# A change to a kernel

A Trainium2 kernel in raw Bass for eight cores. Each change is traced through the code before it is run; then its result is given, and at the end why.

## The inputs

The reference program's inputs, by name, type and shape, before any split over the cores:

~~~text
x: float32 [128, 32, 512]
itok_B_0_15: int32 [128]
itok_B_3_7: int32 [128]
itok_B_2_6: int32 [128]
itok_B_0_7: int32 [128]
itok_B_2182_4065: int32 [128]
_lenS: int32 [128]
L0_cond_weights: float32 [16, 32, 32]
L1_cond_A: float32 [8, 512, 16]
L1_cond_B: float32 [8, 16, 512]
L2_cond_W_gate: float32 [1376, 512]
L2_cond_W_up: float32 [1376, 512]
L2_cond_W_down: float32 [512, 1376]
L2_cond_A_gate: float32 [1, 16, 16, 512]
L2_cond_B_gate: float32 [1, 16, 1376, 16]
L2_cond_A_up: float32 [1, 16, 16, 512]
L2_cond_B_up: float32 [1, 16, 1376, 16]
L2_cond_A_down: float32 [1, 16, 16, 1376]
L2_cond_B_down: float32 [1, 16, 512, 16]
L3_cond_W_sess: float32 [8, 32, 64]
L3_cond_b_sess: float32 [8, 64]
L3_cond_W2: float32 [64, 32]
L3_cond_b2: float32 [32]
~~~

## The kernel

This version passes the check below. Parts that the changes do not touch are left out, as marked.

~~~python
import numpy as np
import concourse.bass as bass
import concourse.mybir as mybir
F32, R32, I32 = mybir.dt.float32, mybir.dt.float32r, mybir.dt.int32
ALU, ACT = mybir.AluOpType, mybir.ActivationFunctionType
CORES = 8
BATCH, CH, T = 128, 32, 512
P = 128
NB = BATCH // CORES
NT = NB * CH
G = NT // P
GB = P // CH
Q = 2
QB = NB // Q
QT = NT // Q
KH = T // P
F = 1376
FC = -(-F // P)
RK = 16
NA0, NA1, NA2, NS = 16, 8, 16, 8
HID, SRC = 64, 32
SIDE = P // 2
SCALE2 = 0.5
EARLY = 4
FIRST = 2
BA = FIRST * 2 * P
B0 = EARLY * 2 * P
B1 = 2 * F - B0 + T
DEFER = 5
NOW = FC - DEFER
PARTS = [(g, 0, T) for g in range(G - 1)] + [(G - 1, 0, T // 2), (G - 1, T // 2, T // 2)]
LATE = len(PARTS) - 1
DVE_LOW = (2, 3)
WRAW, WRING, BRING, DRAW, DRING, ARING = 3, 2, 3, 3, 5, 6
WARM = 7
ADRAW = 3
POOL_PICK = (1, 3)
AW = 32
AS = NB * RK // AW
AU = (FC + 1) // 2
AD_FROM, AD_OVER = 2, 2
RANK_LAG = 3
B3_AT = 3
I_C0, I_C3, I_C2, I_C1, I_LEN, I_SEQ, I_S, I_P3, I_P2, I_PD, I_CD = 0, 4, 12, 14, 30, 38, 42, 43, 44, 45, 46
I_KIND = I_CD + AS
NI = I_KIND + NA0
K_CH, K_AD, K_BLOCK, K_ROWS = 0, 1, 2, 2 + GB
NK = K_ROWS + P // RK
KINDS = NA0 + 1
def width(c):
    return min(P, F - c * P)
def build_program():
    from contextlib import ExitStack
    nc = bass.Bass("TRN2", target_bir_lowering=False)
    def given(name, shape, dt=F32):
        return nc.dram_tensor(name, shape, dt, kind="ExternalInput").ap()
# ... lines 57 to 72 left out
    out = nc.dram_tensor("out", [NT, T], F32, kind="ExternalOutput").ap()
    ctx = ExitStack()
    with ctx:
        def sb(name, shape, dt):
            return ctx.enter_context(nc.sbuf_tensor(name, shape, dt))
        def sem(name):
            return ctx.enter_context(nc.semaphore(name))
        def sems(name, n):
            return [sem(f"{name}{i}") for i in range(n)]
        def f(ap):
            return ap.bitcast(F32)
        def at(place):
            here = [place]
            def alloc(name, shape, dt):
                n = 4
                for s in shape[1:]:
                    n *= s
                t = nc.alloc_sbuf_tensor_at(name, shape, dt, offset=here[0])
                here[0] += -(-n // 32) * 32
                return t
            return alloc
# ... lines 94 to 98 left out
        chosen1 = sb("chosen1", [P, NB], F32)
        live = sb("live", [P, 2 * G], F32)
        seqf = sb("seqf", [P, G], F32)
        steps = sb("steps", [P, T], F32)
        w3whole = sb("w3whole", [P, 2, P], F32)
        b3raw, b3col = sb("b3raw", [NB, P], F32), sb("b3col", [P, 2 * G], F32)
        b2col = sb("b2col", [P, 1], F32)
        w2raw, w2h, w2l = sb("w2raw", [P, 3 * HID], F32), sb("w2h", [P, 3 * HID], R32), sb("w2l", [P, 3 * HID], R32)
        kc = idt[:, NI:NI + NK].bitcast(F32)
        mask8 = sb("mask8", [P, P // RK * CH], F32)
        at_x = nc.sbuf_base
        xth, xtl = sb("xth", [P, KH, NT], R32), sb("xtl", [P, KH, NT], R32)
        place = at(at_x)
        tmask = place("tmask", [P, G, T], F32)
        kept = place("kept", [P, T // 2], F32)
        x3f = place("x3f", [P, G - 1, T], F32)
        tm = sb("tm", [P, NT], F32)
        t1h, t1l = sb("t1h", [P, NT], R32), sb("t1l", [P, NT], R32)
        td = t1h
        tgu_h, tgu_l = sb("tgu_h", [P, 2, NT], R32), sb("tgu_l", [P, 2, NT], R32)
        adh = sb("adh", [P, FC, Q * P], R32)
        at_adl = nc.sbuf_base
        adl = sb("adl", [P, FC, Q * P], R32)
        adt = at(at_adl)("adt", [P, FC, Q * P], F32)
        at_bt0 = nc.sbuf_base
        btraw0 = sb("btraw0", [P, Q, B0], F32)
        place = at(at_bt0)
        w3h, w3l = place("w3h", [P, 2 * G, P], R32), place("w3l", [P, 2 * G, P], R32)
        sil, actf = sb("sil", [P, 2, NT], F32), sb("actf", [P, 2, NT], F32)
        wdraw = sb("wdraw", [P, DRAW, T], F32)
        at_l1 = nc.sbuf_base
        b1raw, b1h, b1l = sb("b1raw", [P, KH * P], F32), sb("b1h", [P, KH * P], R32), sb("b1l", [P, KH * P], R32)
        a1raw, a1h, a1l = sb("a1raw", [P, T], F32), sb("a1h", [P, T], R32), sb("a1l", [P, T], R32)
        place = at(at_l1)
        w3raw, bdl = place("w3raw", [P, 2 * G, P], F32), place("bdl", [P, G, T], R32)
        at_w0 = nc.sbuf_base
        bdh = sb("bdh", [P, G, T], R32)
        place = at(at_w0)
        w0raw, w0i = place("w0raw", [P, CH, KINDS], F32), place("w0i", [P, G, P], F32)
        chosen0, w0sel = place("chosen0", [P, G, KINDS], F32), place("w0sel", [P, G, CH], F32)
        at_bt1 = nc.sbuf_base
        btraw1 = sb("btraw1", [P, Q, B1], F32)
# ... lines 141 to 144 left out
        xraw = at(at_act)("xraw", [P, G, T], F32)
        place = at(at_act)
        x2full = place("x2full", [P, KH, NT], F32)
        tgm = place("tgm", [P, 2, NT], F32)
        adraw = at(at_act + ADRAW * 2 * NT * 4)("adraw", [P, AS, FC * AW], F32)
        w0pick = at(at_act + ADRAW * 2 * NT * 4)("w0pick", [P, G, CH, KINDS], F32)
# ... lines 151 to 155 left out
        wgraw = sb("wgraw", [P, WRAW, 2 * KH * P], F32)
        wgh, wgl = sb("wgh", [P, WRING, 2 * KH * P], R32), sb("wgl", [P, WRING, 2 * KH * P], R32)
        bth, btl = sb("bth", [P, BRING, Q, 2 * P], R32), sb("btl", [P, BRING, Q, 2 * P], R32)
        place = at(at_wgu)
        x3s = place("x3s", [P, 2, 2, T], R32)
        graw = place("graw", [P, 2, 2, T], F32)
        gh, gl = place("gh", [P, 2, 2, T], R32), place("gl", [P, 2, 2, T], R32)
        fo = place("fo", [P, G, T], F32)
        x3whole = place("x3whole", [P, T // 2], F32)
        xp = ctx.enter_context(nc.psum_tensor("xp", [P, G, T], F32))
        turn = [ctx.enter_context(nc.psum_tensor(f"turn{i}", [P, 512], F32)) for i in range(3)]
        rank = ctx.enter_context(nc.psum_tensor("rank", [P, 512], F32))
        def x3_sums(n):
            g, a, w = PARTS[n]
            return xp[:, 0, 0:w] if n == LATE else xp[:, g, a:a + w]
        def x3_kept(n):
            return x3f[:, n, :] if n < G - 1 else x3_sums(n)
        def steps_of(n):
            _, a, w = PARTS[n]
            return slice(a, a + w)
        def hidden(n, h):
            if n < G - 1:
                return [[turn[0], turn[1]], [turn[2], rank]][n % 2][h][:]
            w = PARTS[n][2]
            return (rank if n == LATE else turn[2])[:, h * w:(h + 1) * w]
        def mlp_out(n):
            if n < G - 1:
                return hidden(n, 0)
            return x3_sums(n)
        def second_low(n):
            return (s_gl_dve, DVE_LOW.index(n) + 1) if n in DVE_LOW else (s_gl[1], n + 1 - len([i for i in DVE_LOW if i < n]))
        def before(n):
            return min(n - 2, 1)
        d_ids, d_small = sem("d_ids"), sem("d_small")
        d_x, d_w0 = sems("d_x", Q), sem("d_w0")
        d_b1, d_a1 = sem("d_b1"), sem("d_a1")
        d_agu = sems("d_agu", Q)
        d_ad, d_bta, d_bt0, d_bt1, d_w3, d_b3 = (sem(f"d_{n}") for n in ("ad", "bta", "bt0", "bt1", "w3", "b3"))
        d_wgu, d_wd = sems("d_wgu", WRAW), sems("d_wd", DRAW)
        d_out = sems("d_out", 2)
        s_warm, s_idx, s_cols, s_steps = sem("s_warm"), sem("s_idx"), sem("s_cols"), sem("s_steps")
        s_apart, s_ident = sem("s_apart"), sem("s_ident")
        s_chosen0, s_summed = sem("s_chosen0"), sem("s_summed")
        s_pick_pool, s_pick_dve = sem("s_pick_pool"), sem("s_pick_dve")
# ... lines 200 to 211 left out
        s_tdm, s_tdh, s_tdl = sem("s_tdm"), sem("s_tdh"), sem("s_tdl")
        s_w3h, s_w3l, s_w2h, s_w2l, s_b3t, s_b3c = (sem(f"s_{n}") for n in ("w3h", "w3l", "w2h", "w2l", "b3t", "b3c"))
        s_x3, s_x3h, s_x3l, s_hid, s_gelu = (sem(f"s_{n}") for n in ("x3", "x3h", "x3l", "hid", "gelu"))
        s_x3f = sem("s_x3f")
        s_x3whole, s_w3whole = sem("s_x3whole"), sem("s_w3whole")
        s_with_b2, s_under = sem("s_with_b2"), sem("s_under")
        s_kept, s_moved = sem("s_kept"), sem("s_moved")
        s_gh, s_gl = sems("s_gh", 2), sems("s_gl", 2)
        s_gl_dve = sem("s_gl_dve")
        s_o, s_tmask, s_f1, s_f2, s_f2_last = sem("s_o"), sem("s_tmask"), sem("s_f1"), sem("s_f2"), sem("s_f2_last")
        TURNS = ([("t1", 1), ("agu", 0), ("agu", 1), ("agu", 2), ("agu", 3)]
                 + [(n, c) for c in range(B3_AT + 1) for n in ("gate", "up")]
                 + [("b3", 0)] + [(n, c) for c in range(B3_AT + 1, FC) for n in ("gate", "up")])
        def bank(what):
            return turn[TURNS.index(what) % 3]
        def bank_free(eng, what):
            i = TURNS.index(what)
            if i < 3:
                return
            n, u = TURNS[i - 3]
            eng.wait_ge({"t1": s_t1m, "agu": s_agt, "b3": s_b3c, "gate": s_sil, "up": s_mul}[n], u + 1)
        def side(odd):
            return slice(odd * SIDE, (odd + 1) * SIDE)
        def tokens(ap, odd):
            return ap.rearrange("p (q o n) -> p q o n", o=2, n=P)[:, :, odd, :]
        def half(ap, q):
            return ap[:, :, q * QT:(q + 1) * QT]
        def xp_half(q):
            return xp[:, 2 * q:2 * q + 2, :].rearrange("p b (k n) -> p (b k) n", k=2)
        def t1_bank(q):
            return bank(("t1", q)) if q else rank
        def cols(q):
            return slice(q * QT, (q + 1) * QT)
        def wgu_cols(c):
            return slice(2 * KH * P * c, 2 * KH * P * c + 2 * KH * width(c))
        def raw_b(c):
            m = 2 * width(c)
            return btraw0[:, :, 2 * P * c:2 * P * c + m] if c < EARLY else btraw1[:, :, 2 * P * c - B0:2 * P * c - B0 + m]
        def ad_chunks(u):
            return 2 * u, min(FC, 2 * u + 2)
        def ad_at(c):
            turn_of = c - AD_FROM
            return range(AU * turn_of // AD_OVER, AU * (turn_of + 1) // AD_OVER) if 0 <= turn_of < AD_OVER else range(0)
        def ad_piece(ap, u):
            a, z = ad_chunks(u)
            return ap[:, a:z, :]
        def b_arrived(eng, c):
            eng.wait_ge(d_bta if c < FIRST else d_bt0 if c < EARLY else d_bt1, 16 * Q)
        def pick_w0(engine, g):
            return engine.tensor_tensor(w0pick[:, g], w0raw[:], chosen0[:, g, :].unsqueeze(1).broadcast_to([P, CH, KINDS]), ALU.mult)
        block = ctx.enter_context(nc.Block())
        @block.sync
        def _(sp):
            def load_x(q):
                sp.dma_start(xraw[:, 2 * q:2 * q + 2, :].rearrange("p g t -> p (g t)"),
                             x[:, 2 * q * T:(2 * q + 2) * T]).then_inc(d_x[q], 16)
            sp.dma_start(w0raw[:].rearrange("p d k -> p (d k)"), w0t).then_inc(d_w0, 16)
            load_x(0)
            load_x(1)
            sp.dma_start(b1raw[:], b1t).then_inc(d_b1, 16)
            sp.dma_start(a1raw[:], a1t).then_inc(d_a1, 16)
            def load_wgu(c):
                if c >= WRAW:
                    sp.wait_ge(s_wgl, c - WRAW + 1)
                sp.dma_start(wgraw[:, c % WRAW, 0:2 * KH * width(c)], wgu_t[:, wgu_cols(c)]).then_inc(d_wgu[c % WRAW], 16)
            def load_wd(c):
                if c >= DRAW:
                    sp.wait_ge(s_wdl, c - DRAW + 1)
                sp.dma_start(wdraw[0:width(c), c % DRAW, :], wd_t[c * P:c * P + width(c), :]).then_inc(d_wd[c % DRAW], 16)
            sp.wait_ge(d_agu[0], 16)
            load_wgu(0)
            sp.wait_ge(d_bta, 16 * Q)
            load_wgu(1)
            load_wd(0)
            for dst, src in ((w2raw, w2t), (b2col, b2t)):
                sp.dma_start(dst[:], src).then_inc(d_small, 16)
            for c in range(1, FC):
                if c + 1 < FC:
                    load_wgu(c + 1)
                load_wd(c)
            for n in (0, 1, 3, 2, LATE):
                g = PARTS[n][0]
                sp.wait_ge(*{n: (s_f2, n + 1) for n in range(G - 1)}.get(n, (s_f2_last, n - G + 2)))
                sp.dma_start(out[g * P:(g + 1) * P, steps_of(n)], fo[:, g, steps_of(n)]).then_inc(d_out[g % 2], 16)
            for i, done in enumerate(d_out):
                sp.wait_ge(done, 16 * len([g for g, _, _ in PARTS if g % 2 == i]))
        @block.gpsimd
        def _(pool):
            def gather(dst, table, idx, col, done, rows=P):
                nc.gpsimd.indirect_dma_start(
                    dst, None, table, bass.IndirectOffsetOnAxis(idx[0:rows, col:col + 1], 0)).then_inc(done, 16)
            nc.gpsimd.iota(apart[:], pattern=[[1, P]], base=0, channel_multiplier=-1,
                           allow_small_or_imprecise_dtypes=True).then_inc(s_apart, 1)
            nc.gpsimd.memset(tgm[:], 0.0).then_inc(s_zero, 1)
            nc.gpsimd.memset(w3whole[:], 0.0).then_inc(s_zero, 1)
            pool.wait_ge(d_w0, 16)
            pool.wait_ge(s_chosen0, 1)
            for g in POOL_PICK:
                pick_w0(nc.gpsimd, g).then_inc(s_pick_pool, 1)
            pool.wait_ge(s_idx, 1)
            pool.wait_ge(d_x[0], 16)
            for q in range(Q):
                gather(aguraw[:, q, :], agu_t, idx2, q, d_agu[q])
            def low(dst, src, high, s):
                nc.gpsimd.tensor_tensor(dst, src, f(high), ALU.subtract).then_inc(s, 1)
            def b_low(c):
                pool.wait_ge(s_bth, c + 1)
                m = 2 * width(c)
                low(btl[:, c % BRING, :, 0:m], raw_b(c), bth[:, c % BRING, :, 0:m], s_btl)
            def act_low(c):
                pool.wait_ge(s_acth, c + 1)
                m = width(c)
                low(actl[0:m, c % ARING, :], actf[0:m, c % 2, :], acth[0:m, c % ARING, :], s_actl)
            for q in range(Q):
                gather(btraw0[:, q, 0:BA], bta_t, idx2, q, d_bta)
            def ad_gathers(a, z):
                for b in range(a, z):
                    gather(adraw[:, b, :], ad_t, idxd, b, d_ad)
            pool.wait_ge(s_l1b, Q)
            for q in range(Q):
                gather(btraw0[:, q, BA:B0], bt0_t, idx2, q, d_bt0)
            pool.wait_ge(s_idx, 3)
            ad_gathers(0, 2)
            b_low(0)
            ad_gathers(2, 5)
            b_low(1)
            for c in range(FC):
# ... lines 339 to 343 left out
                if c == 1:
                    pool.wait_ge(s_l2a, 1)
                    for q in range(Q):
                        gather(btraw1[:, q, :], bt1_t, idx2, q, d_bt1)
                if c == 1:
                    gather(b3raw[:], b3t, idt[:, I_S:I_S + 1], 0, d_b3, rows=NB)
                if c in (2, 3):
                    for i in range(G * (c - 2), G * (c - 1)):
                        gather(w3raw[:, i, :], w3t, idx3, i, d_w3)
                if c == EARLY:
                    nc.gpsimd.iota(steps[:], pattern=[[1, T]], base=0, channel_multiplier=0,
                                   allow_small_or_imprecise_dtypes=True).then_inc(s_steps, 1)
                    pool.wait_ge(s_w2h, 1)
                    low(w2l[:], w2raw[:], w2h[:], s_w2l)
            def gelu_low(n):
                g, t = PARTS[n][0], steps_of(n)
                pool.wait_ge(s_gh[1], n + 1)
                if n >= 2:
                    pool.wait_ge(s_o, before(n) + 1)
                low(gl[:, g % 2, 1, t], graw[:, g % 2, 1, t], gh[:, g % 2, 1, t], second_low(n)[0])
            def residual(n):
                pool.wait_ge(s_f1, n + 1)
                nc.gpsimd.tensor_tensor(fo[:, n, :], x3_kept(n), fo[:, n, :], ALU.add).then_inc(s_f2, 1)
            gelu_low(0)
            gelu_low(1)
            residual(0)
            residual(1)
            pool.wait_ge(s_gl_dve, 2)
            residual(2)
        @block.scalar
        def _(act):
            def copy(dst, src, s):
                nc.scalar.activation(dst, src, ACT.Copy).then_inc(s, 1)
            def w_high(c):
                act.wait_ge(d_wgu[c % WRAW], 16 * (c // WRAW + 1))
                if c >= WRING:
                    act.wait_ge(s_up, c - WRING + 1)
                m = 2 * KH * width(c)
                copy(wgh[:, c % WRING, 0:m], wgraw[:, c % WRAW, 0:m], s_wgh)
            def b_high(c):
                b_arrived(act, c)
                if c >= BRING:
                    act.wait_ge(s_up, c - BRING + 1)
                m = 2 * width(c)
                copy(bth[:, c % BRING, :, 0:m], raw_b(c), s_bth)
            def wd_high(c):
                act.wait_ge(d_wd[c % DRAW], 16 * (c // DRAW + 1))
                if c == 0:
                    act.wait_ge(s_agut, G)
                if c >= DRING:
                    act.wait_ge(s_down, c - DRING + 1)
                copy(wdh[0:width(c), c % DRING, :], wdraw[0:width(c), c % DRAW, :], s_wdh)
            def silu(c):
                act.wait_ge(s_gate, c + 1)
                if c >= 2:
                    act.wait_ge(s_mul, c - 1)
                nc.scalar.activation(sil[0:width(c), c % 2, :], bank(("gate", c))[0:width(c), :], ACT.Silu).then_inc(s_sil, 1)
            def act_high(c):
                act.wait_ge(s_mul, c + 1)
                if c == ADRAW:
                    act.wait_ge(s_adt, AS)
                if c >= ARING:
                    act.wait_ge(s_down, c - ARING + 1)
                copy(acth[0:width(c), c % ARING, :], actf[0:width(c), c % 2, :], s_acth)
            def x1_high(q):
                act.wait_ge(s_l0, 2 * q + 2)
                copy(half(xth, q), xp_half(q), s_x1h)
            def t1_high(q):
                act.wait_ge(s_t1m, q + 1)
                copy(t1h[:, cols(q)], tm[:, cols(q)], s_t1h)
            def x2_high(q):
                act.wait_ge(s_l1b, q + 1)
                copy(half(xth, q), xp_half(q), s_x2h)
            def x2_full(q):
                act.wait_ge(s_l1b, q + 1)
                copy(half(x2full, q), xp_half(q), s_x2f)
            def agu_copy(i):
                act.wait_ge(s_agut, i + 1)
                copy(agt[:, i // 2, :, i % 2, :], bank(("agu", i))[:].rearrange("p (k n) -> p k n", n=SIDE), s_agt)
            def ad_high(u):
                if u == 0:
                    act.wait_ge(s_adt, AS)
                copy(ad_piece(adh, u), ad_piece(adt, u), s_adh)
            def tg_high(w):
                act.wait_ge(s_tgm, 2 * (w + 1))
                copy(tgu_h[:, w, :], tgm[:, w, :], s_tgh)
# ... lines 430 to 452 left out
            for c in range(FC):
# ... lines 454 to 461 left out
                if c == 2:
                    act.wait_ge(d_small, 32)
                    copy(w2h[:], w2raw[:], s_w2h)
                if c == B3_AT + 1:
# ... lines 466 to 476 left out
                if c == EARLY:
                    for odd in range(2):
                        for place_of in range(2):
                            copy(bdh[side(place_of), odd:G:2, :], btraw1[side(odd), :, B1 - T:B1], s_bdh)
                act_high(c)
            act.wait_ge(s_up, FC)
            act.wait_ge(s_down, NOW)
            copy(kept[:], xp[:, G - 1, steps_of(LATE)], s_kept)
            for odd in range(2):
                act.wait_ge(s_tdm, odd + 1)
                copy(tokens(td[side(odd)], odd), tokens(tm[side(odd)], odd), s_tdh)
            def x3_high(n):
                g, t, src = PARTS[n][0], steps_of(n), x3_sums(n)
                act.wait_ge(s_x3, n + 1)
                if n >= 2:
                    act.wait_ge(s_hid, 2 * before(n) + 2)
                copy(x3s[0:SIDE, g % 2, 0, t], src[0:SIDE], s_x3h)
                copy(x3s[SIDE:P, g % 2, 1, t], src[SIDE:P], s_x3h)
            def gelu(n):
                g, t = PARTS[n][0], steps_of(n)
                for h in range(2):
                    act.wait_ge(s_hid, 2 * n + (h + 1 if n < G - 1 else 2))
                    if n >= 2:
                        act.wait_ge(s_gl[h], before(n) + 1)
                    if n == 0:
                        act.wait_ge(s_b3c, 1)
                    nc.scalar.activation(graw[:, g % 2, h, t], hidden(n, h), ACT.Gelu,
                                         bias=b3col[:, 2 * g + h:2 * g + h + 1]).then_inc(s_gelu, 1)
            def gelu_high(n):
                g, t = PARTS[n][0], steps_of(n)
                act.wait_ge(s_gelu, 2 * n + 2)
                if n >= 2:
                    act.wait_ge(s_o, before(n) + 1)
                copy(gh[:, g % 2, 1, t], graw[:, g % 2, 1, t], s_gh[1])
            x3_high(0)
            x3_high(1)
            gelu(0)
            gelu_high(0)
            gelu(1)
            gelu_high(1)
            x3_high(2)
            act.wait_ge(s_kept, 1)
            act.wait_ge(s_x3f, 1)
            copy(x3_sums(LATE), kept[:], s_moved)
            x3_high(3)
            gelu(2)
            gelu_high(2)
            act.wait_ge(s_x3l, 2 * G)
            copy(fo[:, G - 1, steps_of(G - 1)], x3_sums(G - 1), s_under)
            act.wait_ge(s_x3, LATE + 1)
            copy(x3whole[:], x3_sums(LATE), s_x3whole)
            gelu(3)
            gelu_high(3)
            gelu(4)
            act.wait_ge(s_x3whole, 1)
            copy(fo[:, G - 1, steps_of(LATE)], x3whole[:], s_under)
        @block.vector
        def _(dve):
            def low(dst, src, high, s):
                nc.vector.tensor_tensor(dst, src, f(high), ALU.subtract).then_inc(s, 1)
            def w_low(c):
                dve.wait_ge(s_wgh, c + 1)
                m = 2 * KH * width(c)
                low(wgl[:, c % WRING, 0:m], wgraw[:, c % WRAW, 0:m], wgh[:, c % WRING, 0:m], s_wgl)
            def wd_low(c):
                dve.wait_ge(s_wdh, c + 1)
                m = width(c)
                low(wdl[0:m, c % DRING, :], wdraw[0:m, c % DRAW, :], wdh[0:m, c % DRING, :], s_wdl)
            def mul(c):
                dve.wait_ge(s_sil, c + 1)
                dve.wait_ge(s_up, c + 1)
                if c >= 2:
                    dve.wait_ge(s_actl, c - 1)
                m = width(c)
                nc.vector.tensor_tensor(actf[0:m, c % 2, :], bank(("up", c))[0:m, :], sil[0:m, c % 2, :], ALU.mult).then_inc(s_mul, 1)
            def w0_sum(g):
                dve.wait_ge(s_pick_pool if g in POOL_PICK else s_pick_dve, g // 2 + 1)
                nc.vector.tensor_reduce(w0sel[:, g, :], w0pick[:, g], axis=mybir.AxisListType.X, op=ALU.add).then_inc(s_summed, 1)
            def w0_plus(g):
                dve.wait_ge(s_summed, g + 1)
                nc.vector.tensor_tensor(
                    w0i[:, g, :].rearrange("p (j d) -> p j d", d=CH), w0sel[:, g, :].unsqueeze(1).broadcast_to([P, GB, CH]),
                    kc[:, K_BLOCK:K_BLOCK + GB].unsqueeze(2).broadcast_to([P, GB, CH]), ALU.mult).then_inc(s_w0i, 1)
            def rows_of(s):
                return mask8[side(s), s * P:(s + 1) * P].unsqueeze(1).broadcast_to([SIDE, Q, P])
            def x1_low(q):
                dve.wait_ge(s_x1h, q + 1)
                low(half(xtl, q), xp_half(q), half(xth, q), s_x1l)
            def t1_mask(q):
                dve.wait_ge(s_l1a, q + 1)
                nc.vector.tensor_tensor(
                    tm[:, cols(q)].rearrange("p (b c) -> p b c", c=CH), t1_bank(q)[:, 0:QT].rearrange("p (b c) -> p b c", c=CH),
                    chosen1[:, q * QB:(q + 1) * QB].unsqueeze(2).broadcast_to([P, QB, CH]), ALU.mult).then_inc(s_t1m, 1)
            def t1_low(q):
                dve.wait_ge(s_t1h, q + 1)
                low(t1l[:, cols(q)], tm[:, cols(q)], t1h[:, cols(q)], s_t1l)
            def x2_low(q):
                dve.wait_ge(s_x2h, q + 1)
                low(half(xtl, q), xp_half(q), half(xth, q), s_x2l)
            def ad_turn(b):
                nc.vector.transpose(adt[:, :, b * AW:(b + 1) * AW], adraw[:, b, :].rearrange("p (c s) -> p c s", s=AW)).then_inc(s_adt, 1)
            def ad_low(u):
                dve.wait_ge(s_adh, u + 1)
                low(ad_piece(adl, u), ad_piece(adt, u), ad_piece(adh, u), s_adl)
            def tg_mask(w):
                if w == 0:
                    dve.wait_ge(s_l2a, 1)
                    dve.wait_ge(s_zero, 1)
                for odd in range(2):
                    nc.vector.scalar_tensor_tensor(
                        out=tokens(tgm[side(odd), w, :], odd), in0=tokens(rank[side(w)], odd),
                        scalar=SCALE2, in1=rows_of(w), op0=ALU.mult, op1=ALU.mult).then_inc(s_tgm, 1)
            def tg_low(w):
                dve.wait_ge(s_tgh, w + 1)
                low(tgu_l[:, w, :], tgm[:, w, :], tgu_h[:, w, :], s_tgl)
            def const(k):
                return kc[:, k:k + 1]
            nc.vector.memset(tm[:], 0.0).then_inc(s_warm, 1)
            nc.vector.memset(chosen0[:, :, NA0:KINDS], 1.0)
            dve.wait_ge(d_ids, 16)
            nc.vector.tensor_tensor(chosen0[:, :, 0:NA0], idt[:, I_C0:I_C0 + G].unsqueeze(2).broadcast_to([P, G, NA0]),
                                    idt[:, I_KIND:I_KIND + NA0].unsqueeze(1).broadcast_to([P, G, NA0]), ALU.is_equal).then_inc(s_chosen0, 1)
            def indices(dst, o, n, k, per):
                nc.vector.scalar_tensor_tensor(out=dst[:], in0=idt[:, o:o + n], scalar=float(per),
                                               in1=idt[:, k:k + 1].broadcast_to([P, n]), op0=ALU.mult, op1=ALU.add).then_inc(s_idx, 1)
            indices(idx2, I_C2, Q, I_P2, RK)
            dve.wait_ge(d_w0, 16)
            dve.wait_ge(s_chosen0, 1)
            pick_w0(nc.vector, 0).then_inc(s_pick_dve, 1)
            w0_sum(0)
            w0_plus(0)
            w0_sum(1)
            pick_w0(nc.vector, 2).then_inc(s_pick_dve, 1)
            w0_plus(1)
            w0_sum(2)
# ... lines 612 to 618 left out
            low(b1l[:], b1raw[:], b1h[:], s_b1l)
            nc.vector.tensor_scalar(chosen1[:], idt[:, I_C1:I_C1 + NB], const(K_AD), None, ALU.is_equal).then_inc(s_cols, 1)
            dve.wait_ge(s_apart, 1)
            nc.vector.tensor_scalar(ident[:], apart[:], 0.0, None, ALU.is_equal).then_inc(s_ident, 1)
            x1_low(1)
            dve.wait_ge(s_cols, 2)
# ... lines 625 to 631 left out
            t1_low(1)
            nc.vector.tensor_scalar(live[:], idt[:, I_LEN:I_LEN + 2 * G], const(K_CH), None, ALU.is_gt).then_inc(s_cols, 1)
            nc.vector.tensor_copy(seqf[:], idt[:, I_SEQ:I_SEQ + G]).then_inc(s_cols, 1)
            x2_low(0)
            x2_low(1)
# ... lines 637 to 641 left out
            for c in range(FC):
# ... lines 643 to 649 left out
                if c == B3_AT:
                    dve.wait_ge(s_b3t, 1)
                    b3p = bank(("b3", 0))[:, 0:NB].rearrange("p (i two) -> p two i", two=2)
                    nc.vector.tensor_copy(b3col[0:HID, :], b3p[0:HID, 0])
                    nc.vector.tensor_copy(b3col[HID:P, :], b3p[HID:P, 1]).then_inc(s_b3c, 1)
                wd_low(c)
                if c == AD_FROM - 1:
# ... lines 657 to 665 left out
                if c == B3_AT + 1:
                    dve.wait_ge(s_w3h, 1)
                    for i in range(2 * G):
                        last = nc.vector.scalar_tensor_tensor(out=w3l[:, i, :], in0=w3raw[:, i, :], scalar=live[:, i:i + 1],
                                                              in1=f(w3h[:, i, :]), op0=ALU.mult, op1=ALU.subtract)
                    last.then_inc(s_w3l, 1)
            dve.wait_ge(s_steps, 1)
            dve.wait_ge(s_up, FC)
            for g in range(G):
                nc.vector.tensor_scalar(tmask[:, g, :], steps[:], seqf[:, g:g + 1], None, ALU.is_lt).then_inc(s_tmask, 1)
            dve.wait_ge(s_down, FC)
            def td_mask(odd):
                nc.vector.scalar_tensor_tensor(
                    out=tokens(tm[side(odd)], odd), in0=tokens(rank[side(odd)], odd),
                    scalar=SCALE2, in1=rows_of(odd), op0=ALU.mult, op1=ALU.mult).then_inc(s_tdm, 1)
            def td_low(odd):
                dve.wait_ge(s_tdh, odd + 1)
                low(tokens(td[side(1 - odd)], odd), tokens(tm[side(odd)], odd), tokens(td[side(odd)], odd), s_tdl)
            td_mask(0)
            td_mask(1)
            td_low(0)
            td_low(1)
            def x3_keep(n):
                dve.wait_ge(s_x3, n + 1)
                nc.vector.tensor_copy(x3_kept(n), x3_sums(n)).then_inc(s_x3f, 1)
            def x3_low(n):
                g, t, src = PARTS[n][0], steps_of(n), x3_sums(n)
                if n >= 2:
                    dve.wait_ge(s_hid, 2 * before(n) + 2)
                dve.wait_ge(s_x3h, 2 * n + 1)
                low(x3s[SIDE:P, g % 2, 0, t], src[0:SIDE], x3s[0:SIDE, g % 2, 0, t], s_x3l)
                dve.wait_ge(s_x3h, 2 * n + 2)
                low(x3s[0:SIDE, g % 2, 1, t], src[SIDE:P], x3s[SIDE:P, g % 2, 1, t], s_x3l)
            def gelu_high(n):
                g, t = PARTS[n][0], steps_of(n)
                dve.wait_ge(s_gelu, 2 * n + 1)
                if n >= 2:
                    dve.wait_ge(s_o, before(n) + 1)
                nc.vector.tensor_copy(gh[:, g % 2, 0, t], graw[:, g % 2, 0, t]).then_inc(s_gh[0], 1)
            def gelu_low(n, sides=(0,)):
                g, t = PARTS[n][0], steps_of(n)
                for h in sides:
                    dve.wait_ge(s_gh[h], n + 1)
                    low(gl[:, g % 2, h, t], graw[:, g % 2, h, t], gh[:, g % 2, h, t], second_low(n)[0] if h else s_gl[0])
            def bias_and_mask(n):
                g, t = PARTS[n][0], steps_of(n)
                dve.wait_ge(s_o, n + 1)
                dve.wait_ge(s_tmask, g + 1)
                nc.vector.scalar_tensor_tensor(out=fo[:, g, t], in0=mlp_out(n), scalar=b2col[:, 0:1],
                                               in1=tmask[:, g, t], op0=ALU.add, op1=ALU.mult).then_inc(s_f1, 1)
            def add_b2(n):
                dve.wait_ge(d_small, 32)
                if n < LATE:
                    dve.wait_ge(s_under, 1)
                else:
                    dve.wait_ge(s_x3whole, 1)
                nc.vector.tensor_scalar(x3_sums(n), x3_sums(n), b2col[:, 0:1], None, ALU.add).then_inc(s_with_b2, 1)
            def lay_over(n):
                g, t = PARTS[n][0], steps_of(n)
                dve.wait_ge(s_under, n - G + 2)
                dve.wait_ge(s_tmask, g + 1)
                dve.wait_ge(s_o, n + 1)
                nc.vector.copy_predicated(fo[:, g, t], tmask[:, g, t].bitcast(I32), x3_sums(n)).then_inc(s_f2_last, 1)
            x3_low(0)
            x3_keep(0)
            x3_low(1)
            x3_keep(1)
            gelu_high(0)
            gelu_low(0)
            gelu_high(1)
            gelu_low(1)
            x3_low(2)
            x3_keep(2)
            bias_and_mask(0)
            x3_low(3)
            bias_and_mask(1)
            gelu_high(2)
            gelu_low(2, (0, 1))
            add_b2(G - 1)
            add_b2(LATE)
            gelu_high(3)
            gelu_low(3, (0, 1))
            bias_and_mask(2)
            lay_over(3)
            lay_over(LATE)
        @block.tensor
        def _(pe):
            def mm(dst, stat, mov, start, stop):
                return nc.tensor.matmul(dst, stat, mov, start=start, stop=stop, skip_group_check=True)
            def passes(dst, sh, sl, mh, ml, first, last):
                mm(dst, sh, mh, first, False)
                mm(dst, sl, mh, False, False)
                return mm(dst, sh, ml, False, last)
            def tr(dst, src, n):
                return nc.tensor.transpose(dst, src, ident[0:n, 0:n])
            def chunk(ap, k):
                return ap[:, k * P:(k + 1) * P]
            def high_passes(dst, sh, sl, mh, first):
                mm(dst, sh, mh, first, False)
                return mm(dst, sl, mh, False, False)
            def layer0(g):
                q = g // 2
                pe.wait_ge(d_x[q], 16)
                pe.wait_ge(s_w0i, g + 1)
                for k in range(KH):
                    last = mm(xp_half(q)[:, k, g % 2 * P:(g % 2 + 1) * P], chunk(xraw[:, g], k), w0i[:, g, :],
                              g % 2 == 0 and k % 2 == 0, False)
                last.then_inc(s_l0, 1)
            def layer1_a(q):
# ... lines 775 to 780 left out
                def weight_low():
                    pe.wait_ge(s_b1l, 1)
                    for k in range(KH):
                        last = mm(t1_bank(q)[:, 0:QT], chunk(b1l, k), half(xth, q)[:, k], False, q == 0 and k == KH - 1)
                    return last
                def x1_low():
                    pe.wait_ge(s_x1l, q + 1)
                    for k in range(KH):
                        last = mm(t1_bank(q)[:, 0:QT], chunk(b1h, k), half(xtl, q)[:, k], False, q == 1 and k == KH - 1)
                    return last
                if q == 0:
# ... lines 792 to 796 left out
            def layer1_b(q):
                pe.wait_ge(s_l1wh, 2)
                pe.wait_ge(s_t1h, q + 1)
                for k in range(KH):
                    mm(xp_half(q)[:, k], chunk(a1h, k), t1h[:, cols(q)], False, False)
                pe.wait_ge(s_a1l, 1)
                for k in range(KH):
                    mm(xp_half(q)[:, k], chunk(a1l, k), t1h[:, cols(q)], False, False)
                pe.wait_ge(s_t1l, q + 1)
                for k in range(KH):
                    last = mm(xp_half(q)[:, k], chunk(a1h, k), t1l[:, cols(q)], False, True)
                last.then_inc(s_l1b, 1)
            def turn_agu(i):
                pe.wait_ge(d_agu[i // 2], 16)
                bank_free(pe, ("agu", i))
                for k in range(KH):
                    last = tr(chunk(bank(("agu", i)), k), chunk(aguraw[:, i // 2], i % 2 * KH + k), P)
                last.then_inc(s_agut, 1)
            def rank_gu(g):
                if g == 0:
                    pe.wait_ge(s_t1m, 1)
                pe.wait_ge(s_agt, 2 * (g // 2) + 2)
                pe.wait_ge(s_x2f, g // 2 + 1)
                for k in range(KH):
                    last = mm(chunk(rank, g), agt[:, g // 2, 2 * k + g % 2, :, :].rearrange("p w n -> p (w n)"), x2full[:, k, g * P:(g + 1) * P], k == 0, k == KH - 1)
                if g == G - 1:
                    last.then_inc(s_l2a, 1)
            def turn_x2(g):
                pe.wait_ge(s_x2l, g // 2 + 1)
                for k in range(KH):
                    nc.tensor.matmul(chunk(xp[:, g], k), x2full[:, k, g * P:(g + 1) * P], ident[:], start=k == 0, stop=False,
                                     is_transpose=True, skip_group_check=True)
            def gate_up(c):
                m = width(c)
                def base(w, name):
                    pe.wait_ge(s_wgl, c + 1)
                    bank_free(pe, (name, c))
                    for k in range(KH):
                        o = (w * KH + k) * m
                        passes(bank((name, c))[0:m, :], wgh[:, c % WRING, o:o + m], wgl[:, c % WRING, o:o + m],
                               xth[:, k], xtl[:, k], k == 0, False)
                def adapter(w, name, done):
                    if c == 0:
                        pe.wait_ge(s_tgl, w + 1)
                    pe.wait_ge(s_btl, c + 1)
                    for q in range(Q):
                        t, b = slice(q * QT, (q + 1) * QT), slice(w * m, (w + 1) * m)
                        last = passes(bank((name, c))[0:m, t], bth[:, c % BRING, q, b], btl[:, c % BRING, q, b],
                                      tgu_h[:, w, t], tgu_l[:, w, t], False, True)
                    last.then_inc(done, 1)
# ... lines 847 to 853 left out
            def down(c, g, dst=None, of=slice(0, T)):
                m, i = width(c), c % ARING
                t = slice(g * P, (g + 1) * P)
                return passes(xp[:, g, of] if dst is None else dst, acth[0:m, i, t], actl[0:m, i, t],
                              wdh[0:m, c % DRING, of], wdl[0:m, c % DRING, of], False, False)
            def down_rank(c):
                m, i = width(c), c % ARING
                if c < NOW:
                    pe.wait_ge(s_adl, c // 2 + 1)
                else:
                    pe.wait_ge(s_actl, c + 1)
                for q in range(Q):
                    t = slice(q * QT, (q + 1) * QT)
                    last = passes(rank[:, t], chunk(adh[0:m, c], q), chunk(adl[0:m, c], q),
                                  acth[0:m, i, t], actl[0:m, i, t], c == 0 and q == 0, c == FC - 1)
                last.then_inc(s_down, 1)
            def parts_ready(c):
                pe.wait_ge(s_actl, c + 1)
                pe.wait_ge(s_wdl, c + 1)
            def down_now(c):
                parts_ready(c)
                for g in range(G):
                    down(c, g)
            def down_adapter(n):
                g, t = PARTS[n][0], steps_of(n)
                own = slice(g * P, (g + 1) * P)
                if n == 0:
                    pe.wait_ge(s_bdl, 4)
                pe.wait_ge(s_tdl, g % 2 + 1)
                mm(x3_sums(n), td[:, own], bdh[:, g, t], False, False)
                mm(x3_sums(n), td[:, own], bdl[:, g, t], False, True).then_inc(s_x3, 1)
            def layer3_a(n):
                if n == 0:
                    pe.wait_ge(s_w3l, 1)
                if n >= 2:
                    pe.wait_ge(s_f1, before(n) + 1)
                g = PARTS[n][0]
                for h in range(2):
                    pe.wait_ge(s_x3l, 2 * n + h + 1)
                    mm(hidden(n, h), w3h[:, 2 * g + h, :], x3s[:, g % 2, h, steps_of(n)], True, False)
                    mm(hidden(n, h), w3l[:, 2 * g + h, :], x3s[:, g % 2, h, steps_of(n)], False, True).then_inc(s_hid, 1)
            def layer3_a_late():
                pe.wait_ge(s_w3whole, 2)
                pe.wait_ge(s_f1, before(LATE) + 1)
                pe.wait_ge(s_x3whole, 1)
                for h in range(2):
                    mm(hidden(LATE, h), w3whole[:, h, :], x3whole[:], True, True).then_inc(s_hid, 1)
            def layer3_b_late():
                pe.wait_ge(d_small, 32)
                pe.wait_ge(s_with_b2, 2)
                for h in range(2):
                    o = HID * (1 - h)
                    pe.wait_ge(s_gelu, 2 * LATE + h + 1)
                    last = mm(mlp_out(LATE), w2raw[:, o:o + P], graw[:, (G - 1) % 2, h, steps_of(LATE)], False, h == 1)
                last.then_inc(s_o, 1)
            def layer3_b(n, halves=(0, 1)):
                g, t = PARTS[n][0], steps_of(n)
                if n == 0:
                    pe.wait_ge(s_w2l, 1)
                if n == G - 1:
                    pe.wait_ge(s_with_b2, 1)
                for h in halves:
                    o = HID * (1 - h)
                    pe.wait_ge(s_gh[h], n + 1)
                    high_passes(mlp_out(n), w2h[:, o:o + P], w2l[:, o:o + P], gh[:, g % 2, h, t], h == 0 and n < G - 1)
                    pe.wait_ge(*(second_low(n) if h else (s_gl[0], n + 1)))
                    last = mm(mlp_out(n), w2h[:, o:o + P], gl[:, g % 2, h, t], False, h == 1)
                    if h == 1:
                        last.then_inc(s_o, 1)
            pe.wait_ge(s_warm, 1)
            for _ in range(WARM):
                mm(rank[:, 0:QT], tm[:, 0:P], tm[:, 0:QT], True, True)
            for g in range(G):
                layer0(g)
            layer1_a(0)
            layer1_a(1)
            pe.wait_ge(s_ident, 1)
            turn_agu(0)
            turn_agu(1)
            layer1_b(0)
# ... lines 934 to 958 left out
            def downs(g, chunks):
                for c in chunks:
                    down(NOW + c, g)
            def downs_half(n, chunks):
                for c in chunks:
                    down(NOW + c, G - 1, x3_sums(n), steps_of(n))
# ... lines 965 to 991 left out
def tables(a):
# ... lines 993 to 1009 left out
    return {
        "w0t": c(np.tile(np.concatenate([f("L0_cond_weights").transpose(1, 2, 0), np.eye(CH, dtype=np.float32)[:, :, None]], 2)
# ... lines 1012 to 1024 left out
        "b2t": c(np.tile(f("L3_cond_b2"), GB).reshape(P, 1)),
    }
def integers(a, core):
    own = lambda name: np.asarray(a[name], dtype=np.int32)[core * NB:(core + 1) * NB]
    by_group = lambda v: np.repeat(v.reshape(G, GB), CH, 1).T
    by_side = lambda v: np.tile(np.repeat(v.reshape(2 * G, 2), CH, 1), (1, 2)).T
# ... lines 1031 to 1049 left out
def kernel(**inputs):
    from concourse.bass_utils import run_bass_kernel_spmd
    nc = build_program()
    shared = tables(inputs)
    x = np.asarray(inputs["x"], dtype=np.float32).reshape(CORES, G, P, T).transpose(0, 2, 1, 3).reshape(CORES, P, G * T)
    maps = [dict(shared, x=np.ascontiguousarray(x[i]), ids=integers(inputs, i)) for i in range(CORES)]
    res = run_bass_kernel_spmd(nc, maps, core_ids=list(range(CORES)))
    return np.stack([res.results[i]["out"] for i in range(CORES)]).reshape(BATCH, CH, T)
~~~

## The check

Each version is built for the chip and then run in the instruction-level simulator with its race detector on. The run must end, and the outputs must be finite and agree with the reference within bounds. A version can fail by a data race, a semaphore race, a deadlock, NaN or inf, wrong values, a read of memory that it has not written, or a refusal by the build. The simulator fills memory that was never written with NaN and refuses most reads of bytes that still belong to an earlier tile. The race detector takes semaphore waits and drains, with what follows from them, as order. Queue order serves between TensorE's matmuls and transposes, except in the row-tile case below; on another engine it does not order a compute instruction's write after an earlier compute instruction's read, whatever the distance. It also counts as data races, when nothing orders them, two engines on one PSUM bank and 32-partition quadrant, reads included; two matmuls from different row tiles of one tiling mode into one bank and quadrant; and two Pool instructions in which different Q7 cores both read or both write the same 16 partitions, the cores being counted from each operand's start partition. A wait on an engine's compute instruction covers its earlier compute instructions. Most reads of SBUF or PSUM bytes last written under another tensor's name are refused, padding included.

## Change 1, to the kernel above

~~~diff
--- before.py
+++ after.py
@@ -111,7 +111,7 @@
         place = at(at_x)
         tmask = place("tmask", [P, G, T], F32)
         kept = place("kept", [P, T // 2], F32)
-        x3f = place("x3f", [P, G - 1, T], F32)
+        x3f = place("x3f", [P, T], F32)
         tm = sb("tm", [P, NT], F32)
         t1h, t1l = sb("t1h", [P, NT], R32), sb("t1l", [P, NT], R32)
         td = t1h
@@ -168,8 +168,6 @@
         def x3_sums(n):
             g, a, w = PARTS[n]
             return xp[:, 0, 0:w] if n == LATE else xp[:, g, a:a + w]
-        def x3_kept(n):
-            return x3f[:, n, :] if n < G - 1 else x3_sums(n)
         def steps_of(n):
             _, a, w = PARTS[n]
             return slice(a, a + w)
@@ -179,9 +177,7 @@
             w = PARTS[n][2]
             return (rank if n == LATE else turn[2])[:, h * w:(h + 1) * w]
         def mlp_out(n):
-            if n < G - 1:
-                return hidden(n, 0)
-            return x3_sums(n)
+            return x3_sums(n) if n else hidden(0, 0)
         def second_low(n):
             return (s_gl_dve, DVE_LOW.index(n) + 1) if n in DVE_LOW else (s_gl[1], n + 1 - len([i for i in DVE_LOW if i < n]))
         def before(n):
@@ -289,9 +285,12 @@
                 if c + 1 < FC:
                     load_wgu(c + 1)
                 load_wd(c)
-            for n in (0, 1, 3, 2, LATE):
+            for n in range(LATE + 1):
                 g = PARTS[n][0]
-                sp.wait_ge(*{n: (s_f2, n + 1) for n in range(G - 1)}.get(n, (s_f2_last, n - G + 2)))
+                if n == 0:
+                    sp.wait_ge(s_f2, 1)
+                else:
+                    sp.wait_ge(s_f2_last, n)
                 sp.dma_start(out[g * P:(g + 1) * P, steps_of(n)], fo[:, g, steps_of(n)]).then_inc(d_out[g % 2], 16)
             for i, done in enumerate(d_out):
                 sp.wait_ge(done, 16 * len([g for g, _, _ in PARTS if g % 2 == i]))
@@ -361,15 +360,12 @@
                 if n >= 2:
                     pool.wait_ge(s_o, before(n) + 1)
                 low(gl[:, g % 2, 1, t], graw[:, g % 2, 1, t], gh[:, g % 2, 1, t], second_low(n)[0])
-            def residual(n):
-                pool.wait_ge(s_f1, n + 1)
-                nc.gpsimd.tensor_tensor(fo[:, n, :], x3_kept(n), fo[:, n, :], ALU.add).then_inc(s_f2, 1)
+            def residual():
+                pool.wait_ge(s_f1, 1)
+                nc.gpsimd.tensor_tensor(fo[:, 0, :], x3f[:], fo[:, 0, :], ALU.add).then_inc(s_f2, 1)
             gelu_low(0)
             gelu_low(1)
-            residual(0)
-            residual(1)
-            pool.wait_ge(s_gl_dve, 2)
-            residual(2)
+            residual()
         @block.scalar
         def _(act):
             def copy(dst, src, s):
@@ -508,13 +504,17 @@
                 if n >= 2:
                     act.wait_ge(s_o, before(n) + 1)
                 copy(gh[:, g % 2, 1, t], graw[:, g % 2, 1, t], s_gh[1])
+            def under(n):
+                copy(fo[:, PARTS[n][0], steps_of(n)], x3_sums(n), s_under)
             x3_high(0)
             x3_high(1)
+            under(1)
             gelu(0)
             gelu_high(0)
             gelu(1)
             gelu_high(1)
             x3_high(2)
+            under(2)
             act.wait_ge(s_kept, 1)
             act.wait_ge(s_x3f, 1)
             copy(x3_sums(LATE), kept[:], s_moved)
@@ -522,7 +522,7 @@
             gelu(2)
             gelu_high(2)
             act.wait_ge(s_x3l, 2 * G)
-            copy(fo[:, G - 1, steps_of(G - 1)], x3_sums(G - 1), s_under)
+            under(3)
             act.wait_ge(s_x3, LATE + 1)
             copy(x3whole[:], x3_sums(LATE), s_x3whole)
             gelu(3)
@@ -685,9 +685,9 @@
             td_mask(1)
             td_low(0)
             td_low(1)
-            def x3_keep(n):
-                dve.wait_ge(s_x3, n + 1)
-                nc.vector.tensor_copy(x3_kept(n), x3_sums(n)).then_inc(s_x3f, 1)
+            def x3_keep():
+                dve.wait_ge(s_x3, 1)
+                nc.vector.tensor_copy(x3f[:], x3_sums(0)).then_inc(s_x3f, 1)
             def x3_low(n):
                 g, t, src = PARTS[n][0], steps_of(n), x3_sums(n)
                 if n >= 2:
@@ -707,45 +707,45 @@
                 for h in sides:
                     dve.wait_ge(s_gh[h], n + 1)
                     low(gl[:, g % 2, h, t], graw[:, g % 2, h, t], gh[:, g % 2, h, t], second_low(n)[0] if h else s_gl[0])
-            def bias_and_mask(n):
-                g, t = PARTS[n][0], steps_of(n)
-                dve.wait_ge(s_o, n + 1)
-                dve.wait_ge(s_tmask, g + 1)
-                nc.vector.scalar_tensor_tensor(out=fo[:, g, t], in0=mlp_out(n), scalar=b2col[:, 0:1],
-                                               in1=tmask[:, g, t], op0=ALU.add, op1=ALU.mult).then_inc(s_f1, 1)
+            def bias_and_mask():
+                dve.wait_ge(d_small, 32)
+                dve.wait_ge(s_o, 1)
+                dve.wait_ge(s_tmask, 1)
+                nc.vector.scalar_tensor_tensor(out=fo[:, 0, :], in0=mlp_out(0), scalar=b2col[:, 0:1],
+                                               in1=tmask[:, 0, :], op0=ALU.add, op1=ALU.mult).then_inc(s_f1, 1)
             def add_b2(n):
                 dve.wait_ge(d_small, 32)
                 if n < LATE:
-                    dve.wait_ge(s_under, 1)
+                    dve.wait_ge(s_under, n)
                 else:
                     dve.wait_ge(s_x3whole, 1)
                 nc.vector.tensor_scalar(x3_sums(n), x3_sums(n), b2col[:, 0:1], None, ALU.add).then_inc(s_with_b2, 1)
             def lay_over(n):
                 g, t = PARTS[n][0], steps_of(n)
-                dve.wait_ge(s_under, n - G + 2)
+                dve.wait_ge(s_under, n)
                 dve.wait_ge(s_tmask, g + 1)
                 dve.wait_ge(s_o, n + 1)
                 nc.vector.copy_predicated(fo[:, g, t], tmask[:, g, t].bitcast(I32), x3_sums(n)).then_inc(s_f2_last, 1)
             x3_low(0)
-            x3_keep(0)
+            x3_keep()
             x3_low(1)
-            x3_keep(1)
+            add_b2(1)
             gelu_high(0)
             gelu_low(0)
             gelu_high(1)
             gelu_low(1)
             x3_low(2)
-            x3_keep(2)
-            bias_and_mask(0)
+            bias_and_mask()
+            add_b2(2)
             x3_low(3)
-            bias_and_mask(1)
+            lay_over(1)
             gelu_high(2)
             gelu_low(2, (0, 1))
             add_b2(G - 1)
             add_b2(LATE)
             gelu_high(3)
             gelu_low(3, (0, 1))
-            bias_and_mask(2)
+            lay_over(2)
             lay_over(3)
             lay_over(LATE)
         @block.tensor
@@ -885,8 +885,10 @@
             def layer3_a(n):
                 if n == 0:
                     pe.wait_ge(s_w3l, 1)
-                if n >= 2:
-                    pe.wait_ge(s_f1, before(n) + 1)
+                if n == 2:
+                    pe.wait_ge(s_f1, 1)
+                if n == G - 1:
+                    pe.wait_ge(s_gelu, 4)
                 g = PARTS[n][0]
                 for h in range(2):
                     pe.wait_ge(s_x3l, 2 * n + h + 1)
@@ -894,13 +896,13 @@
                     mm(hidden(n, h), w3l[:, 2 * g + h, :], x3s[:, g % 2, h, steps_of(n)], False, True).then_inc(s_hid, 1)
             def layer3_a_late():
                 pe.wait_ge(s_w3whole, 2)
-                pe.wait_ge(s_f1, before(LATE) + 1)
+                pe.wait_ge(s_gelu, 4)
                 pe.wait_ge(s_x3whole, 1)
                 for h in range(2):
                     mm(hidden(LATE, h), w3whole[:, h, :], x3whole[:], True, True).then_inc(s_hid, 1)
             def layer3_b_late():
                 pe.wait_ge(d_small, 32)
-                pe.wait_ge(s_with_b2, 2)
+                pe.wait_ge(s_with_b2, LATE)
                 for h in range(2):
                     o = HID * (1 - h)
                     pe.wait_ge(s_gelu, 2 * LATE + h + 1)
@@ -910,12 +912,12 @@
                 g, t = PARTS[n][0], steps_of(n)
                 if n == 0:
                     pe.wait_ge(s_w2l, 1)
-                if n == G - 1:
-                    pe.wait_ge(s_with_b2, 1)
+                if n > 0:
+                    pe.wait_ge(s_with_b2, n)
                 for h in halves:
                     o = HID * (1 - h)
                     pe.wait_ge(s_gh[h], n + 1)
-                    high_passes(mlp_out(n), w2h[:, o:o + P], w2l[:, o:o + P], gh[:, g % 2, h, t], h == 0 and n < G - 1)
+                    high_passes(mlp_out(n), w2h[:, o:o + P], w2l[:, o:o + P], gh[:, g % 2, h, t], h == 0 and n == 0)
                     pe.wait_ge(*(second_low(n) if h else (s_gl[0], n + 1)))
                     last = mm(mlp_out(n), w2h[:, o:o + P], gl[:, g % 2, h, t], False, h == 1)
                     if h == 1:
~~~

### Trace

1. Hunks in order.
   - `x3f` shrinks from [P, 3, 512] to [P, 512]; `x3_kept` goes.
   - `mlp_out(n)` is turn[0] for n = 0 and `x3_sums(n)` (xp banks) for n = 1 to 4.
   - sync stores parts 0..4 in order, on `s_f2` ≥ 1 and then `s_f2_last` ≥ n.
   - Pool keeps one `residual()`; residuals 1 and 2 and the wait on `s_gl_dve` go.
   - ACT gets `under(n)`: xp bank n to `fo[:, g, t]`, counting `s_under`. It is called after `x3_high(1)`, after `x3_high(2)` and, as n = 3, in the old place.
   - DVE: one `x3_keep()` and one `bias_and_mask()`; new `add_b2(1)`, `add_b2(2)`, `lay_over(1)`, `lay_over(2)`; new thresholds on `s_under`.
   - PE: `layer3_a(2)` waits `s_f1` ≥ 1; `layer3_a(3)` and the late one wait `s_gelu` ≥ 4; `layer3_b(n)` waits `s_with_b2` ≥ n, the late one ≥ 4; start is set only for n = 0.

2. Parts: PARTS = (0,0,512), (1,0,512), (2,0,512), (3,0,256), (3,256,256); LATE = 4. Part 4's sums lie in xp bank 0, columns 0 to 255. Each xp group of 512 fp32 is 2 KiB, one bank.

3. Memory: `x3f` has one writer, `nc.vector.tensor_copy(x3f[:], x3_sums(0))`, and one reader, `residual()`. The reader waits `s_f1` ≥ 1. `bias_and_mask()` is later on DVE than the keep, and a wait on it covers earlier DVE instructions. The shrink moves nothing else, since `x3f` is last in its overlay.

4. Early writing of fo: `under(1)` now writes `fo[:, 1, :]` sooner. ACT has already passed `act.wait_ge(s_up, FC)`, so PE has finished with the gate/up weight rings, whose low parts PE awaited through `s_wgl` and `s_btl`. The definition of at_wgu is left out, so the exact overlay cannot be laid out; the ring tensors printed are closed by that wait.

5. Semaphore counts. `s_under`: part 1 gives 1, part 2 gives 2, part 3 gives 3, LATE gives 4. `add_b2(n)` waits n for 1, 2, 3 and `lay_over(n)` waits n for 1 to 4, so they agree. `s_with_b2`: 1, 2, 3, 4 in DVE order; `layer3_b(1)`, (2), (3) wait 1, 2, 3 and the late one waits 4. `s_f2_last`: 1 to 4 match sync's n. `s_x3f` reaches 1, which is all ACT asks.

6. Hidden banks. Part 2 uses turn[0], turn[1]; turn[0] held `mlp_out(0)`, whose reader counts `s_f1` = 1, and `layer3_a(2)` waits for it. Turn[1] was read by gelu(0), which precedes that through `s_o`. Part 3 uses turn[2] and part 4 rank, both held by hidden(1), whose gelus bring `s_gelu` to 4. Since `mlp_out(1)` is now xp bank 1, no DVE read of turn[2] remains. These close.

7. Is bank 1 free of another engine while `under(1)` reads it? ACT's queue is:
   - `x3_high(1)`: wait `s_x3` ≥ 2; copy partitions 0-63 (`s_x3h` = 3); copy partitions 64-127 (`s_x3h` = 4).
   - `under(1)`: `copy(fo[:, PARTS[n][0], steps_of(n)], x3_sums(n), s_under)`, all 128 partitions of bank 1, with no wait of its own.

   DVE's queue is `x3_low(1)`: wait `s_x3h` ≥ 3, read `src[0:SIDE]` of bank 1 (`s_x3l` = 3); wait `s_x3h` ≥ 4, read `src[SIDE:P]` (`s_x3l` = 4). The two DVE reads are released by the copies just before `under(1)`. ACT never waits on `s_x3l` before `under(1)`, and DVE waits on `s_under` only afterwards, in `add_b2(1)`. Nothing orders the second DVE read and the ACT read in either direction, and both touch bank 1 in the quadrants of partitions 64-127. The Trainium skill's PSUM page counts ScalarE and VectorE reads of the same bank and quadrant as a collision. The check counts it as a data race too.

8. Could a later wait or a chain order them? The only ACT wait on `s_x3l` is `act.wait_ge(s_x3l, 2 * G)`, value 8, directly before `under(3)`. It protects part 3 alone. `x3_high(1)` waits on `s_x3`, a PE increment at the end of `down_adapter(1)`, earlier than either read. No chain runs from `x3_low(1)` to `under(1)`.

9. Part 2 repeats this. `x3_high(2)` brings `s_x3h` to 6, then `under(2)` reads bank 2 unguarded, while `x3_low(2)` waits only for 5 and 6 before reading bank 2.

10. A second fault concerns `add_b2(1)`. It writes `x3_sums(1)` in place on DVE right after `x3_low(1)` has read it. Its waits are `d_small` ≥ 32 and `s_under` ≥ 1; neither implies `s_x3l` ≥ 4. On DVE, queue order does not order a write after an earlier read for this detector. For part 3 the `s_x3l` wait before `under(3)` supplied that order through `s_under`. For part 1 it is missing. For part 2, `bias_and_mask()` stands between, but its waits (`d_small` ≥ 32, `s_o` ≥ 1, `s_tmask` ≥ 1) do not cover `x3_low(2)` either.

11. Bank 0: `x3_keep()` reads after `x3_low(0)` has waited for both high copies, and ACT overwrites columns 0-255 after `s_x3f` ≥ 1, which covers the earlier `x3_low(0)`. This closes.

12. Accumulation: `layer3_b(1)` uses start false on bank 1. The earlier matmuls there set the bits, and the DVE add leaves them, so the values would accumulate properly. Operand kinds are legal: `copy_predicated` takes its data from PSUM and its mask from SBUF, as for part 3.

13. Deadlock: ACT reaches `under(1)` and `under(2)` before anything that depends on `lay_over`. `x3_high(3)` needs `s_hid` ≥ 4, given by part 1's hidden matmuls. DVE's `lay_over(1)` needs `s_o` ≥ 2, which depends on PE calls in lines 965 to 991, left out. No cycle shows among the printed lines.

14. Weighing: the bank 1 conflict of `under(1)` with `x3_low(1)` is unordered on every schedule and comes first in the tail. The unordered write of `add_b2(1)` follows, then the same pair in bank 2. The forecast is that the race detector stops the version on PSUM accesses of ACT and DVE in xp bank 1.

Verdict before the run: it fails with a data race (chance of passing: 3 in 100).

### Result

The version failed with a data race.

~~~text
PsumBankConflict: PSUM bank conflict (core 0): DVE READ(xp) and the earlier Activation READ(xp) both use PSUM bank 1, partitions 0-31, and nothing orders them: the earlier instruction is Activation instruction #102 and engine DVE is only synchronized with Activation instructions through #100.
Prior Instruction I-473 : ACT Activation out=[dt.float32@fo_66_set+512:[[2048, 128], [1, 512]]] in=[dt.float32@xp_set+512:[[2048, 128], [1, 512]], 0, 1, 0] func=ActivationFunctionType.Copy  update:S[s_under]++1
Current Instruction I-740 : DVE TensorTensor out=[dt.float32r@x3s_62_set+132096:[[2048, 64], [1, 512]]] in=[dt.float32@xp_set+512:[[2048, 64], [1, 512]], dt.float32@x3s_62_set+1024:[[2048, 64], [1, 512]]] op=AluOpType.subtract  update:S[s_x3l]++1
~~~

## Trying a fix

Step 7 found it: Activation #102 is `under(1)`, and I-740 is the lower half of `x3_low(1)`, synchronized only through #100. Steps 9 and 10 name the same gap in bank 2 and before `add_b2`. `under(n)` must wait for both `x3_low(n)` reads, `s_x3l` ≥ 2n + 2.

~~~diff
--- before.py
+++ after.py
@@ -506,4 +506,5 @@
                 copy(gh[:, g % 2, 1, t], graw[:, g % 2, 1, t], s_gh[1])
             def under(n):
+                act.wait_ge(s_x3l, 2 * n + 2)
                 copy(fo[:, PARTS[n][0], steps_of(n)], x3_sums(n), s_under)
             x3_high(0)
~~~

The waits are for 4, 6 and 8, reached after both lows of parts 1, 2 and 3. Through `s_under` they also order each `add_b2(n)` after those reads. No cycle shows: DVE needs only earlier ACT copies, and `add_b2` follows the lows. The risks are the early writes of `fo` over an overlay whose base is left out, and the left-out PE call order. Neither shows a conflict in printed lines, so a pass is likely. Chance of passing: 85 in 100.

The patched version passed the check.

The run confirms that the patched version passes the check, not on a chip, where it was not run. The patch cures the fault: the three waits hold each `under(n)` behind the reads. It gives up an overlap, since `gelu(0)` now queues behind `x3_low(1)`. The older wait before `under(3)` is redundant. "DVE needs only earlier ACT copies" is false: `x3_low(2)` also waits on `s_hid` from PE, and `add_b2(1)` on `d_small`. No run tested the waits singly.

## Why change 1 failed

The deciding rule is that two engines may not use one bank and quadrant unordered, reads included. It comes from the message and the Trainium skill's PSUM page.

The first kernel kept part 1 on DVE with `x3_keep(1)`, so ACT had no such read. Its one such copy, for part 3, stood behind `act.wait_ge(s_x3l, 2 * G)`.

A chip can be harmed too (not run). `under(1)` starts about when the second low read is released, and the skill says colliding readers mostly get wrong data and raise an error.

The trace in hindsight. Steps 7 and 8 decided it, and both hold. Step 7 argued the second low read against `under(1)`; the message names the first, which is equally unordered. Step 9 says that `x3_low(2)` "waits only for 5 and 6", which is false: it also waits for `s_hid` ≥ 2. That count comes from part 0's hidden matmuls and orders nothing against `under(2)`, so the step's conclusion stands.

Step 10's unordered write of `add_b2(1)` is a separate fault that no run showed alone. In the patched version `s_x3l` at 4 and then `s_under` at 1 put that write after both low reads. Part 2 is closed by `s_x3l` at 6 and then `s_under` at 2, which also removes step 9's pair.

Steps 4 and 13 rested partly on left-out lines. The failing result did not settle them; the patched version's pass shows that it ends and that the check finds no conflict from the early writes of `fo`.

To carry over. When a change adds a PSUM access on one engine beside another engine's access to the same bank and 32-partition quadrant, reads included, check that waits order the two in some direction; a semaphore that releases the other engine's access, raised before the new one, does not order the new one.
